# A change to a kernel

A Trainium2 kernel in Tile for eight cores. Each change is traced through the code before it is run; then its result is given, and at the end why.

## The inputs

From the reference program:

~~~python
kernel_name = 'mk_flamingo_gated_d2_seqx_r2_693188'
~~~

The reference program's inputs, by name, type and shape, before any split over the cores:

~~~text
x: bfloat16 [2, 2048, 512]
ctx_768: bfloat16 [2, 128, 384]
g_xattn: bfloat16 [2]
g_ffn: bfloat16 [2]
L0_xattn_Wq: bfloat16 [512, 512]
L0_xattn_bq: bfloat16 [512]
L0_xattn_Wkv: bfloat16 [1024, 384]
L0_xattn_bkv: bfloat16 [1024]
L0_xattn_Wo: bfloat16 [512, 512]
L0_xattn_bo: bfloat16 [512]
L0_ffn_w_router: bfloat16 [512]
L0_ffn_W_qkv: bfloat16 [1536, 512]
L0_ffn_W_out: bfloat16 [512, 512]
L0_ffn_g1: bfloat16 [512]
L0_ffn_g2: bfloat16 [512]
L0_ffn_W1: bfloat16 [1365, 512]
L0_ffn_W2: bfloat16 [1365, 512]
L0_ffn_W3: bfloat16 [512, 1365]
L1_xattn_Wq: bfloat16 [512, 1024]
L1_xattn_Wk: bfloat16 [384, 1024]
L1_xattn_Wv: bfloat16 [384, 1024]
L1_xattn_Wo: bfloat16 [1024, 512]
L1_xattn_bo: bfloat16 [512]
L1_ffn_w1: bfloat16 [2048, 512]
L1_ffn_conv_w: bfloat16 [2048, 1, 3]
L1_ffn_conv_b: bfloat16 [2048]
L1_ffn_w2: bfloat16 [512, 2048]
~~~

## The kernel

This version passes the check below. Parts that the changes do not touch are left out, as marked.

~~~python
import numpy as np
import ml_dtypes
import concourse.bass as bass
from concourse import mybir
from concourse.masks import make_identity
F32, BF = mybir.dt.float32, mybir.dt.bfloat16
ALU = mybir.AluOpType
ACT = mybir.ActivationFunctionType
AX = mybir.AxisListType
GROUP = [list(range(8))]
TINY = 1.2e-38
NEG = -1.0e30
MAGIC = 12582912.0
ALL8 = ("core_a", "core_b", "hbm")
def input_shard_spec():
    return {
        "x": ("core_a", ("core_b", "hbm"), None),
        "ctx_768": ("core_a", None, None),
        "L0_ffn_W_qkv": (ALL8, None),
        "L0_ffn_W_out": (ALL8, None),
        "L1_ffn_w1": (ALL8, None),
        "L1_ffn_w2": (None, ALL8),
    }
def _core_table():
    t = np.zeros((8, 128, 72), np.float32)
    for c in range(8):
        b, r = divmod(c, 4)
        t[c, :, 0] = b == 0
        t[c, :, 1] = b == 1
        for rr in range(4):
            for k in range(4):
                t[c, :, 2 + rr * 4 + k] = TINY if rr < r else 0.0
                t[c, :, 18 + rr * 4 + k] = rr != r
                t[c, :, 34 + rr * 4 + k] = NEG if rr == r else 0.0
        if r > 0:
            t[c, :, 50 + c - 1] = 1.0
        if r < 3:
            t[c, :, 58 + c + 1] = 1.0
        for a in range(2):
            f = a * 91 + np.arange(91)
            t[c, :91, 66 + a] = (f < 169) | (c == 7)
    return t.reshape(8 * 128, 72)
def _causal_table():
    t = np.zeros((8, 128, 256), np.float32)
    for c in range(8):
        q = 64 * (c % 4) + np.arange(128) % 64
        t[c] = np.where(np.arange(256)[None, :] <= q[:, None], 0.0, NEG)
    return t.reshape(8 * 128, 256)
def _const_table():
    ind0 = np.zeros((128, 4, 128), np.float32)
    ind1 = np.zeros((128, 8, 128), np.float32)
    for j in range(4):
        for e in range(4):
            ind0[32 * j + e, e] = -1.0
    for j in range(2):
        for e in range(8):
            ind1[64 * j + e, e] = -1.0
    return np.concatenate([ind0.reshape(128, -1), ind1.reshape(128, -1)], 1).astype(ml_dtypes.bfloat16)
def kernel(tc, ins, outs):
    nc = tc.nc
    ins = {k: v[:] for k, v in ins.items()}
    V, S, G, PE = nc.vector, nc.scalar, nc.gpsimd, nc.tensor
    out = outs[0]
    pid = nc.partition_id()
# ... lines 65 to 67 left out
    with es:
        cp = es.enter_context(tc.sbuf_pool(name="const", bufs=1))
        wk = es.enter_context(tc.sbuf_pool(name="work", bufs=1))
        psA = es.enter_context(tc.psum_pool(name="psA", bufs=2))
        psB = es.enter_context(tc.psum_pool(name="psB", bufs=4))
        def pa(shape, dt=F32):
            return psA.tile(shape, dt, name="pa", tag="A")
        def pb(shape, dt=F32):
            return psB.tile(shape, dt, name="pb", tag="B")
        flip = [0]
        def evac(o, i):
            flip[0] ^= 1
            if flip[0]:
                V.tensor_copy(o, i)
            else:
                S.copy(o, i)
        x_sb = wk.tile([128, 4, 512], BF, name="x_sb", tag="xs")
        nc.sync.dma_start(out=x_sb[:], in_=ins["x"][0].rearrange("(t p) d -> p t d", p=128))
        ctx_sb = cp.tile([128, 384], BF, name="ctx_sb")
        nc.scalar.dma_start(out=ctx_sb[:], in_=ins["ctx_768"][0])
        l0n = wk.tile([128, 7168], BF, name="l0n", tag="A")
        wq0n = l0n[:, 0:2048].rearrange("p (t d) -> p t d", t=4)
        wo0n = l0n[:, 2048:4096].rearrange("p (t d) -> p t d", t=4)
        wkvn = l0n[:, 4096:7168].rearrange("p (t d) -> p t d", t=8)
        nc.sync.dma_start(out=wq0n, in_=ins["L0_xattn_Wq"].rearrange("(t p) d -> p t d", p=128))
        nc.scalar.dma_start(out=wkvn, in_=ins["L0_xattn_Wkv"].rearrange("(t p) d -> p t d", p=128))
        nc.sync.dma_start(out=wo0n, in_=ins["L0_xattn_Wo"].rearrange("(t p) d -> p t d", p=128))
        vec = cp.tile([32, 128], BF, name="vec")
        nc.scalar.dma_start(out=vec[0:4, :], in_=ins["L0_xattn_bq"].rearrange("(t p) -> t p", p=128))
        nc.scalar.dma_start(out=vec[4:8, :], in_=ins["L0_ffn_g1"].rearrange("(t p) -> t p", p=128))
        nc.scalar.dma_start(out=vec[8:12, :], in_=ins["L0_ffn_g2"].rearrange("(t p) -> t p", p=128))
        nc.scalar.dma_start(out=vec[12:28, :], in_=ins["L1_ffn_conv_b"].rearrange("(t p) -> t p", p=128))
        bkv_v = ins["L0_xattn_bkv"].rearrange("(t j k d) -> k t j d", t=4, j=4, k=2)
        nc.scalar.dma_start(out=vec[28:32, :].rearrange("t (j d) -> t j d", j=4), in_=bkv_v[0])
        bv_row = cp.tile([1, 512], BF, name="bv_row")
        nc.scalar.dma_start(out=bv_row[:].rearrange("o (t j d) -> o t j d", t=4, j=4), in_=bkv_v[1].unsqueeze(0))
        bo0 = cp.tile([1, 512], BF, name="bo0")
        nc.scalar.dma_start(out=bo0[:], in_=ins["L0_xattn_bo"].unsqueeze(0))
        bo1 = cp.tile([1, 512], BF, name="bo1")
        nc.scalar.dma_start(out=bo1[:], in_=ins["L1_xattn_bo"].unsqueeze(0))
        cwn = cp.tile([16, 384], BF, name="cwn")
        nc.scalar.dma_start(out=cwn[:], in_=ins["L1_ffn_conv_w"].rearrange("(t p) o k -> t (p o k)", p=128))
        gsb = cp.tile([128, 4], BF, name="gsb")
        nc.scalar.dma_start(out=gsb[:, 0:2], in_=ins["g_xattn"].unsqueeze(0).broadcast_to([128, 2]))
        nc.scalar.dma_start(out=gsb[:, 2:4], in_=ins["g_ffn"].unsqueeze(0).broadcast_to([128, 2]))
        wr_bc = cp.tile([128, 512], BF, name="wr_bc")
        nc.scalar.dma_start(out=wr_bc[:], in_=ins["L0_ffn_w_router"].unsqueeze(0).broadcast_to([128, 512]))
        cst_d = nc.inline_tensor(_const_table(), name="cst_tab")
        cst = cp.tile([128, 1536], BF, name="cst")
        nc.sync.dma_start(out=cst[:], in_=cst_d[:, :])
        ind0 = cst[:, 0:512].rearrange("p (e c) -> p e c", e=4)
        ind1 = cst[:, 512:1536].rearrange("p (e c) -> p e c", e=8)
        tab_d = nc.inline_tensor(_core_table(), name="core_tab")
        tab = cp.tile([128, 72], F32, name="tab")
        nc.sync.dma_start(out=tab[:], in_=tab_d[bass.ds(pid * 128, 128), :])
        cau_d = nc.inline_tensor(_causal_table(), name="causal_tab")
        cau = cp.tile([128, 256], F32, name="cau")
        nc.sync.dma_start(out=cau[:], in_=cau_d[bass.ds(pid * 128, 128), :])
        w12n = wk.tile([128, 2, 1024], BF, name="w12n", tag="x1b")
        w1n = w12n[:, 0, :].rearrange("p (a d) -> p a d", a=2)
        w2n = w12n[:, 1, :].rearrange("p (a d) -> p a d", a=4)
        nc.sync.dma_start(out=w1n, in_=ins["L1_ffn_w1"].rearrange("(t p) d -> p t d", p=128))
        nc.sync.dma_start(out=w2n, in_=ins["L1_ffn_w2"].rearrange("(t p) c -> p t c", p=128))
        n2 = wk.tile([128, 2304], BF, name="n2", tag="att", bufs=2)
        qkvn = n2[0:96, 0:1024].rearrange("p (a d) -> p a d", a=2)
        outn = n2[0:64, 1024:1536]
        f3n = n2[:, 1536:1536 + 728].rearrange("p (t f) -> p t f", t=4)
        n1 = wk.tile([128, 2048], BF, name="n1", tag="att", bufs=2)
        f1n = n1[0:91, 0:1024].rearrange("p (a d) -> p a d", a=2)
        f2n = n1[0:91, 1024:2048].rearrange("p (a d) -> p a d", a=2)
        nc.sync.dma_start(out=qkvn, in_=ins["L0_ffn_W_qkv"].rearrange("(t p) d -> p t d", p=96))
        nc.sync.dma_start(out=outn, in_=ins["L0_ffn_W_out"][:, :])
        f0 = pid * 169
        nc.sync.dma_start(out=f1n, in_=ins["L0_ffn_W1"][bass.ds(f0, 182), :].rearrange("(a p) d -> p a d", p=91))
        nc.sync.dma_start(out=f2n, in_=ins["L0_ffn_W2"][bass.ds(f0, 182), :].rearrange("(a p) d -> p a d", p=91))
        nc.sync.dma_start(out=f3n, in_=ins["L0_ffn_W3"][:, bass.ds(f0, 182)].rearrange("(t p) f -> p t f", p=128))
        wk1 = wk.tile([128, 3, 1024], BF, name="wk1", tag="kvA")
        nc.sync.dma_start(out=wk1[:], in_=ins["L1_xattn_Wk"].rearrange("(t p) e -> p t e", p=128))
        wv1 = wk.tile([128, 3, 1024], BF, name="wv1", tag="kvB")
        nc.sync.dma_start(out=wv1[:], in_=ins["L1_xattn_Wv"].rearrange("(t p) e -> p t e", p=128))
        wqo1 = wk.tile([128, 8192], BF, name="wqo1", tag="E")
        wq1 = wqo1[:, 0:4096].rearrange("p (t e) -> p t e", t=4)
        wo1 = wqo1[:, 4096:8192].rearrange("p (t e) -> p t e", t=8)
        nc.sync.dma_start(out=wq1, in_=ins["L1_xattn_Wq"].rearrange("(t p) e -> p t e", p=128))
        nc.sync.dma_start(out=wo1, in_=ins["L1_xattn_Wo"].rearrange("(t p) e -> p t e", p=128))
        idb = cp.tile([128, 128], BF, name="idb")
        make_identity(nc, idb[:])
        idf = cp.tile([128, 128], F32, name="idf")
        make_identity(nc, idf[:])
        ones = cp.tile([128, 128], BF, name="ones")
        V.memset(ones[:], 1.0)
        onesf = cp.tile([128, 128], F32, name="onesf")
        V.memset(onesf[:], 1.0)
        tri = cp.tile([128, 128], F32, name="tri")
        G.memset(tri[:], 0.0)
        G.affine_select(out=tri[:], in_=tri[:], compare_op=ALU.is_ge, fill=TINY, base=0,
                        pattern=[[-1, 128]], channel_multiplier=1)
        iot = cp.tile([64, 4], F32, name="iot")
        G.iota(iot[:], pattern=[[64, 4]], base=0, channel_multiplier=1, allow_small_or_imprecise_dtypes=True)
        mhalf = cp.tile([128, 64], F32, name="mhalf")
        V.memset(mhalf[:], -0.5)
        mxp = cp.tile([128, 4, 128], BF, name="mxp")
        V.memset(mxp[:], 0.0)
        mxp1 = mxp
        tg = cp.tile([128, 4], F32, name="tg")
        S.activation(tg[:], gsb[:], ACT.Tanh)
        tx0, tx1, tf0, tf1 = (tg[:, i:i + 1] for i in range(4))
        vt_ps = pb([128, 32], BF)
        PE.transpose(vt_ps[:, :], vec[:], idb[0:32, 0:32])
        vt = cp.tile([128, 32], F32, name="vt")
        V.tensor_copy(vt[:], vt_ps[:, :])
        bqT, g1T, g2T, cbT, bkT = vt[:, 0:4], vt[:, 4:8], vt[:, 8:12], vt[:, 12:28], vt[:, 28:32]
        cwT_ps = pb([128, 3, 16], BF)
        for k in range(3):
            PE.transpose(cwT_ps[:, k, :], cwn[:].rearrange("t (p k) -> t k p", k=3)[:, k, :], idb[0:16, 0:16])
        cwT = cp.tile([128, 3, 16], F32, name="cwT")
        V.tensor_copy(cwT[:], cwT_ps[:])
        def rstd_of(var_ap, shape, eps, name):
            t = wk.tile(shape, F32, name=name)
            G.tensor_scalar(t[:], var_ap, eps, None, ALU.add)
            r = wk.tile(shape, F32, name=name + "r")
            G.tensor_tensor(r[:], t[:], mhalf[0:shape[0], 0:shape[1]], ALU.pow)
            return r
        def stats(xt, P, n, name):
            st = wk.tile([P, n, 6], F32, name=name + "st")
            mv = wk.tile([P, n, 2], F32, name=name + "mv")
            for t in range(n):
                V.bn_stats(st[:, t, :], xt[:, t, :])
                V.bn_aggr(mv[:, t, :], st[:, t, :])
            return mv
        def to_T(src, n, name):
            dst = wk.tile([128, 4, n * 128], BF, name=name, tag="uT")
            for t in range(n):
                p = pb([128, 4, 128], BF)
                for d in range(4):
                    PE.transpose(p[:, d, :], src[:, t, d * 128:(d + 1) * 128], idb[:])
                evac(dst[:, :, t * 128:(t + 1) * 128], p[:])
            return dst
        l0t = wk.tile([128, 7168], BF, name="l0t", tag="C")
        def wT(src, nrow, ncol, dst):
            for r in range(0, nrow, 2):
                nn = min(2, nrow - r)
                p = pb([128, ncol, nn * 128], BF)
                for i in range(nn):
                    for c in range(ncol):
                        PE.transpose(p[:, c, i * 128:(i + 1) * 128], src[:, r + i, c * 128:(c + 1) * 128], idb[:])
                evac(dst[:, :, r * 128:(r + nn) * 128], p[:])
            return dst
        mv0 = stats(x_sb, 128, 4, "ln0")
        r0 = rstd_of(mv0[:, :, 1], [128, 4], 1e-5, "ln0e")
        u0 = wk.tile([128, 4, 512], BF, name="u0", tag="ub")
# ... lines 219 to 221 left out
        for c in range(3):
            PE.transpose(cT_ps[:, c, :], ctx_sb[:, c * 128:(c + 1) * 128], idb[:])
        cT = cp.tile([128, 3, 128], BF, name="cT")
        evac(cT[:], cT_ps[:])
        wq0T = wT(wq0n, 4, 4, l0t[:, 0:2048].rearrange("p (t d) -> p t d", t=4))
        kvv = l0t[:, 4096:7168].rearrange("p (c k e) -> p c k e", c=3, k=2)
        for r in range(0, 8, 2):
            p = pb([128, 3, 256], BF)
            for i in range(2):
                for c in range(3):
                    PE.transpose(p[:, c, i * 128:(i + 1) * 128], wkvn[:, r + i, c * 128:(c + 1) * 128], idb[:])
            pv4 = p[:].rearrange("p c (h k d) -> p c h k d", h=4, k=2)
            for k in range(2):
                evac(kvv[:, :, k, r * 64:r * 64 + 128].rearrange("p c (h d) -> p c h d", h=4), pv4[:, :, :, k, :])
        u0T = to_T(u0, 4, "u0T")
        wo0T = wT(wo0n, 4, 4, l0t[:, 2048:4096].rearrange("p (t d) -> p t d", t=4))
        sc0 = float(1.0 / np.sqrt(32.0))
        kT0 = wk.tile([128, 4, 128], BF, name="kT0")
        for e in range(4):
            p = pb([128, 128])
            for c in range(3):
                PE.matmul(p[:, :], lhsT=kvv[:, c, 0, e * 128:(e + 1) * 128], rhs=cT[:, c, :], start=c == 0, stop=c == 2)
            V.tensor_scalar(kT0[:, e, :], p[:, :], bkT[:, e:e + 1], None, ALU.add)
        v0 = wk.tile([128, 512], BF, name="v0")
        p = pb([128, 512])
        for c in range(3):
            PE.matmul(p[:, :], lhsT=cT[:, c, :], rhs=kvv[:, c, 1, :],
                      start=c == 0, stop=False)
        PE.matmul(p[:, :], lhsT=ones[0:1, :], rhs=bv_row[:], start=False, stop=True)
        evac(v0[:], p[:, :])
        qT0 = [wk.tile([128, 512], BF, name="qT0", tag="qo", bufs=10) for _ in range(4)]
        for e in range(4):
            p = pb([128, 512])
            for d in range(4):
                PE.matmul(p[:, :], lhsT=wq0T[:, d, e * 128:(e + 1) * 128], rhs=u0T[:, d, :], start=d == 0, stop=d == 3)
            V.tensor_scalar(qT0[e][:], p[:, :], bqT[:, e:e + 1], sc0, ALU.add, ALU.mult)
        def exchange(o, i, how, pat, stream=None):
            with tc.collective(replica_groups=GROUP, shared_outs=[o], sems=1, stream=stream) as cc:
                inc = cc.remote_dma_broadcast_einops(o, i, remote_sem=cc.sems[0], **{how: pat})
                cc.wait_inc(cc.sems[0], inc, acquire=[o])
        wqo = wk.tile([128, 8192], BF, name="wqo", tag="B")
        wqkvT = wqo[:, 0:6144].rearrange("p (t c) -> p t c", t=4)
        woutT = wqo[:, 6144:8192].rearrange("p (t c) -> p t c", t=4)
        fw2T = wk.tile([128, 4, 1456], BF, name="fw2T", tag="D")
        fw3T = wk.tile([91, 16, 512], BF, name="fw3T", tag="A")
        fw1T = wk.tile([128, 4, 1456], BF, name="fw1T", tag="C")
        shr = wk.tile([128, 768 + 256 + 728 * 2 + 1024], BF, name="shr", tag="m4b")
# ... lines 269 to 304 left out
        wsum = wk.tile([128, 2], F32, name="wsum")
        V.tensor_reduce(wsum[:, 0:1], w1n, AX.XY, ALU.add, apply_absolute_value=True)
        V.tensor_reduce(wsum[:, 1:2], w2n, AX.XY, ALU.add, apply_absolute_value=True)
        wsa = wk.tile([128, 8, 2], F32, name="wsa")
        exchange(wsa[:], wsum[:], "repeat", "R p f -> S p R f", stream="q")
        ws2 = wk.tile([128, 2], F32, name="ws2")
        V.reduce_sum(ws2[:], wsa[:].rearrange("p r f -> p f r"), AX.X)
        p = pb([128, 2])
        PE.matmul(p[:, :], lhsT=onesf[:], rhs=ws2[:], start=True, stop=True)
        sw = cp.tile([128, 2], F32, name="sw")
        V.tensor_scalar(sw[:], p[:, :], 1.0 / (2048 * 512), 1e-5, ALU.mult, ALU.max)
        isw = wk.tile([128, 2], F32, name="isw")
        V.reciprocal(isw[:], sw[:])
        wqs = [wk.tile([128, 1024], BF, name="wqb0", tag="f512", bufs=3), wk.tile([128, 1024], BF, name="wqb1", tag="M2")]
        for k in range(2):
            for hf in range(2):
                a = wk.tile([128, 512], F32, name="wqa", tag="rc", bufs=2)
                sl_ = slice(hf * 512, (hf + 1) * 512)
                G.tensor_scalar(a[:], w12n[:, k, sl_], isw[:, k:k + 1], MAGIC, ALU.mult, ALU.add)
                G.tensor_scalar(a[:], a[:], MAGIC, 1.0, ALU.subtract, ALU.min)
                G.tensor_scalar(wqs[k][:, sl_], a[:], -1.0, None, ALU.max)
        s_w1 = wk.tile([128, 4, 256], BF, name="s_w1")
        p = pb([128, 4, 256], BF)
        for d in range(4):
            for a in range(2):
                PE.transpose(p[:, d, a * 128:(a + 1) * 128], wqs[0][:, a * 512 + d * 128:a * 512 + (d + 1) * 128], idb[:])
        evac(s_w1[:], p[:])
        s_w2 = wk.tile([128, 2, 512], BF, name="s_w2")
        p = pb([128, 2, 512], BF)
        for c in range(2):
            for d in range(4):
                PE.transpose(p[:, c, d * 128:(d + 1) * 128], wqs[1][:, d * 256 + c * 128:d * 256 + (c + 1) * 128], idb[:])
        evac(s_w2[:], p[:])
        def attention(qT, kT, v, dh, ind, mxt, name):
            nj, ne = 128 // dh, 16 * dh // 128
            maxT = wk.tile([128, 512], BF, name=name + "maxT", tag="maxT")
            pm = pb([128, 512], BF)
            jj = max(1, nj // 2)
            for t in range(4):
                for jh in range(0, nj, jj):
                    p = pa([128, jj, ne, 128])
                    for j in range(jh, jh + jj):
                        for e in range(ne):
                            PE.matmul(p[:, j - jh, e, :], lhsT=qT[e][j * dh:(j + 1) * dh, t * 128:(t + 1) * 128],
                                      rhs=kT[j * dh:(j + 1) * dh, e, :], start=True, stop=True)
                    V.reduce_max(mxt[:, t, :].rearrange("p (j r) -> p j r", j=nj)[:, jh:jh + jj, 0:ne], p[:], AX.X)
                PE.transpose(pm[:, t * 128:(t + 1) * 128], mxt[:, t, :], idb[:])
            evac(maxT[:], pm[:, :])
            oT = []
            for e in range(ne):
                att = wk.tile([128, nj, 512], BF, name=name + "att", tag="att", bufs=2)
                for jh in range(0, nj, 2):
                    p = pa([128, 2, 512])
                    for j in range(jh, jh + 2):
                        js = slice(j * dh, (j + 1) * dh)
                        PE.matmul(p[:, j - jh, :], lhsT=kT[js, e, :], rhs=qT[e][js, :], start=True, stop=False)
                        PE.matmul(p[:, j - jh, :], lhsT=ind[js, e, :], rhs=maxT[js, :], start=False, stop=True)
                    S.activation(att[:, jh:jh + 2, :], p[:], ACT.Exp)
                po = pb([128, 512])
                ps = pb([128, 512])
                for j in range(nj):
                    js = slice(j * dh, (j + 1) * dh)
                    h = e * nj + j
                    PE.matmul(po[js, :], lhsT=v[:, h * dh:(h + 1) * dh], rhs=att[:, j, :], start=True, stop=True)
                    PE.matmul(ps[js, :], lhsT=ones[:, 0:dh], rhs=att[:, j, :], start=True, stop=True)
                rc = wk.tile([128, 512], F32, name=name + "rc", tag="rc", bufs=2)
                V.reciprocal(rc[:], ps[:, :])
                o = wk.tile([128, 512], BF, name=name + "oT", tag="qo", bufs=10)
                V.tensor_tensor(o[:], po[:, :], rc[:], ALU.mult)
                oT.append(o)
            return oT
        oT0 = attention(qT0, kT0, v0, 32, ind0, mxp, "a0")
        x1 = cp.tile([128, 4, 512], F32, name="x1")
        for t in range(4):
            p = pb([128, 512])
            for e in range(4):
                PE.matmul(p[:, :], lhsT=oT0[e][:, t * 128:(t + 1) * 128], rhs=wo0T[:, e, :], start=e == 0, stop=False)
            PE.matmul(p[:, :], lhsT=ones[0:1, :], rhs=bo0[:], start=False, stop=True)
            V.scalar_tensor_tensor(x1[:, t, :], p[:, :], tx0, x_sb[:, t, :], ALU.mult, ALU.add)
        x1b = wk.tile([128, 4, 512], BF, name="x1b", tag="x1b")
        S.copy(x1b[:], x1[:])
        sc1 = 0.125
        kT1 = cp.tile([128, 8, 128], BF, name="kT1")
        for ee in range(2):
            p = pb([128, 4, 128])
            for i in range(4):
                e = ee * 4 + i
                for c in range(3):
                    PE.matmul(p[:, i, :], lhsT=wk1[:, c, e * 128:(e + 1) * 128], rhs=cT[:, c, :], start=c == 0, stop=c == 2)
            evac(kT1[:, ee * 4:ee * 4 + 4, :], p[:])
        v1 = cp.tile([128, 1, 1024], BF, name="v1")
        for k in range(2):
            p = pb([128, 512])
            for c in range(3):
                PE.matmul(p[:, :], lhsT=cT[:, c, :], rhs=wv1[:, c, k * 512:(k + 1) * 512], start=c == 0, stop=c == 2)
            evac(v1[:, 0, k * 512:(k + 1) * 512], p[:, :])
        mv1 = stats(x1, 128, 4, "ln1")
        r1 = rstd_of(mv1[:, :, 1], [128, 4], 1e-5, "ln1e")
        sown = cp.tile([128, 4], F32, name="sown")
        x2 = x1
        for t in range(4):
            u1 = wk.tile([128, 512], F32, name="u1", tag="f512", bufs=3)
            V.tensor_scalar(u1[:], x1[:, t, :], mv1[:, t, 0:1], r1[:, t:t + 1], ALU.subtract, ALU.mult)
            jk = wk.tile([128, 512], F32, name="jk", tag="f512", bufs=3)
            V.tensor_tensor_reduce(jk[:], u1[:], wr_bc[:], 1.0, 0.0, ALU.mult, ALU.add, sown[:, t:t + 1])
            V.scalar_tensor_tensor(x2[:, t, :], u1[:], tf0, x1[:, t, :], ALU.mult, ALU.add)
        sall = cp.tile([128, 8, 4], F32, name="sall")
        exchange(sall[:], sown[:], "repeat", "R p f -> S p R f")
        sj = wk.tile([128, 16], F32, name="sj")
        V.tensor_copy(sj[:].rearrange("p (r t) -> p r t", r=4), sall[:, bass.ds(b4, 4), :])
        V.tensor_tensor(sj[:], sj[:], tab[:, 18:34], ALU.mult)
        V.tensor_tensor(sj[:], sj[:], tab[:, 34:50], ALU.add)
        sb_ps = pb([128, 512])
        for t in range(4):
            PE.transpose(sb_ps[:, t * 128:(t + 1) * 128], sown[:, t:t + 1].to_broadcast([128, 128]), idf[:])
        s_bc = wk.tile([128, 512], F32, name="s_bc", tag="sbc")
        V.tensor_copy(s_bc[:], sb_ps[:, :])
        rk = pb([128, 512])
        for t in range(4):
            M = wk.tile([128, 512], BF, name="M", tag="M", bufs=3)
# ... lines 425 to 431 left out
        for k in range(16):
            M = wk.tile([128, 512], BF, name="M", tag="M", bufs=3)
            V.tensor_scalar(M[:], s_bc[:], sj[:, k:k + 1], tab[:, 2 + k:3 + k], ALU.subtract, ALU.is_lt)
            PE.matmul(rk[:, :], lhsT=ones[:], rhs=M[:], start=False, stop=k == 15)
        PT = cp.tile([64, 4, 512], BF, name="PT")
# ... lines 437 to 442 left out
        P = wk.tile([128, 4, 256], BF, name="P", tag="P")
        evac(P[:].rearrange("p t (g s) -> p t g s", g=4), Pp[:])
        sel = wk.tile([128, 4], F32, name="sel")
        V.reduce_max(sel[:], P[:], AX.X)
        snd = wk.tile([128, 8, 4, 64], BF, name="snd", tag="kvB")
# ... lines 448 to 456 left out
        rcv = wk.tile([128, 8, 4, 64], BF, name="rcv", tag="m4b")
# ... lines 458 to 462 left out
        x1s = wk.tile([64, 1, 512], F32, name="x1s")
# ... lines 464 to 466 left out
        us = wk.tile([64, 512], F32, name="us")
        V.tensor_scalar(us[:], x1s[:, 0, :], mvs[:, 0, 0:1], rs[:], ALU.subtract, ALU.mult)
        def ms_of(src, name):
            st = wk.tile([64, 6], F32, name=name + "st")
            mv = wk.tile([64, 2], F32, name=name + "mv")
            V.bn_stats(st[:], src)
            V.bn_aggr(mv[:], st[:])
            m2 = wk.tile([64, 1], F32, name=name + "m2")
            V.scalar_tensor_tensor(m2[:], mv[:, 0:1], mv[:, 0:1], mv[:, 1:2], ALU.mult, ALU.add)
            return rstd_of(m2[:], [64, 1], 1e-6, name + "e")
        def small_T(src, name, gT=None):
            p = pb([128, 4, 64], BF)
            for d in range(4):
                PE.transpose(p[:, d, :], src[:, d * 128:(d + 1) * 128], idb[0:64, 0:64])
            dst = wk.tile([128, 4, 64], BF, name=name)
            if gT is None:
                V.tensor_copy(dst[:], p[:])
            else:
                V.tensor_tensor(dst[:], p[:], gT.unsqueeze(2).to_broadcast([128, 4, 64]), ALU.mult)
            return dst
        rr1 = ms_of(us[:], "rm1")
        hs1 = wk.tile([64, 512], BF, name="hs1", tag="hs")
        V.tensor_scalar(hs1[:], us[:], rr1[:], None, ALU.mult)
        hT = small_T(hs1, "hT", g1T)
        hall = wk.tile([128, 8, 256], BF, name="hall", tag="kvB")
        exchange(hall[:], hT[:].rearrange("p d s -> p (d s)"), "repeat", "R p f -> S p R f")
        hb = wk.tile([128, 4, 4, 64], BF, name="hb", tag="hb")
        V.tensor_copy(hb[:].rearrange("p d r s -> p r d s"), hall[:, bass.ds(b4, 4), :].rearrange("p r (d s) -> p r d s", d=4))
        hbv = hb[:].rearrange("p d r s -> p d (r s)")
        qTm = wk.tile([128, 4, 64], BF, name="qTm")
# ... lines 497 to 501 left out
        kvm = wk.tile([128, 2, 1024], BF, name="kvm", tag="xs")
        kTm = kvm[:, 0, :].rearrange("p (e k) -> p e k", e=4)
        vm = kvm[:, 1, :].rearrange("p (k e) -> p k e", k=2)
# ... lines 505 to 516 left out
        sm = wk.tile([128, 8, 256], F32, name="sm", tag="kvA")
        mm = wk.tile([128, 8], F32, name="mm")
        for jh in range(2):
# ... lines 520 to 528 left out
        pm = wk.tile([128, 8, 256], BF, name="pm", tag="kvB")
        ssum = wk.tile([128, 8], F32, name="ssum")
        for i in range(8):
            S.activation(pm[:, i, :], sm[:, i, :], ACT.Exp, bias=mm[:, i:i + 1], accum_out=ssum[:, i:i + 1])
        rsum = wk.tile([128, 8], F32, name="rsum")
        V.reciprocal(rsum[:], ssum[:])
        pmT = wk.tile([128, 2, 8, 128], BF, name="pmT", tag="m4b")
        for k in range(2):
            p = pb([128, 8, 128], BF)
            for i in range(8):
                PE.transpose(p[:, i, :], pm[:, i, k * 128:(k + 1) * 128], idb[:])
            evac(pmT[:, k], p[:])
        def pv_out(pT, nk, v, dh, rsm, woT, ne, name, bias=None):
            nj = 128 // dh
            npr = 8 // nj
            po = pb([128, npr, nj, dh])
            for j in range(nj):
                for pr in range(npr):
                    for hh in range(2):
                        h = (2 * pr + hh) * nj + j
                        for k in range(nk):
                            PE.matmul(po[64 * hh:64 * hh + 64, pr, j, :], lhsT=pT[:, k, j * npr + pr, 64 * hh:64 * hh + 64],
                                      rhs=v[:, k, h * dh:(h + 1) * dh], start=k == 0, stop=k == nk - 1)
            on = wk.tile([128, npr, nj, dh], BF, name=name + "on")
            V.tensor_tensor(on[:], po[:], rsm[:].rearrange("p (j r) -> p r j", j=nj).unsqueeze(3).to_broadcast([128, npr, nj, dh]), ALU.mult)
            pt = pb([128, npr, 128], BF)
            for pr in range(npr):
                PE.transpose(pt[:, pr, :], on[:, pr].rearrange("p j d -> p (j d)"), idb[:])
            oT = wk.tile([128, ne, 64], BF, name=name + "oT_s")
            V.tensor_copy(oT[:], pt[:].rearrange("p r (h q) -> p (r h) q", h=2))
            y = pb([64, 512])
            for e in range(ne):
                PE.matmul(y[:, :], lhsT=oT[:, e, :], rhs=woT[:, e, :], start=e == 0, stop=(e == ne - 1 and bias is None))
            if bias is not None:
                PE.matmul(y[:, :], lhsT=ones[0:1, 0:64], rhs=bias[:], start=False, stop=True)
            return y
        xa = pv_out(pmT, 2, vm, 32, rsum, woutT, 4, "m")
        rr = wk.tile([64, 512], F32, name="rr")
        V.tensor_tensor(rr[:], xa[:, :], us[:], ALU.add)
        rr2 = ms_of(rr[:], "rm2")
        hs2 = wk.tile([64, 512], BF, name="hs2", tag="hs")
        V.tensor_scalar(hs2[:], rr[:], rr2[:], None, ALU.mult)
        h2T = small_T(hs2, "h2T", g2T)
        gT = wk.tile([91, 16, 64], BF, name="gT", tag="sbc")
        for hf in range(2):
            p1 = pb([91, 8, 64])
            p2 = pb([91, 8, 64])
            for i in range(8):
                f = hf * 8 + i
                for d in range(4):
                    PE.matmul(p1[:, i, :], lhsT=fw1T[:, d, f * 91:(f + 1) * 91], rhs=h2T[:, d, :], start=d == 0, stop=d == 3)
                for d in range(4):
                    PE.matmul(p2[:, i, :], lhsT=fw2T[:, d, f * 91:(f + 1) * 91], rhs=h2T[:, d, :], start=d == 0, stop=d == 3)
            th = wk.tile([91, 8, 64], F32, name="th", tag="f512", bufs=3)
            S.activation(th[:], p1[:], ACT.Tanh, scale=0.5)
            sl = wk.tile([91, 8, 64], F32, name="sl", tag="f512", bufs=3)
# ... lines 585 to 592 left out
        dl = us
        V.tensor_tensor(dl[:], rr[:], us[:], ALU.subtract)
        V.tensor_scalar(dl[:], dl[:], tg[0:64, 2:3], None, ALU.mult)
        w1qT = wk.tile([128, 4, 2048], BF, name="w1qT", tag="B")
        w2qT = wk.tile([128, 16, 512], BF, name="w2qT", tag="C")
# ... lines 598 to 604 left out
        u2 = wk.tile([128, 4, 512], BF, name="u2", tag="ub")
        for t in range(4):
            V.tensor_scalar(u2[:, t, :], x2[:, t, :], mv2[:, t, 0:1], r2[:, t:t + 1], ALU.subtract, ALU.mult)
        u2T = to_T(u2, 4, "u2T")
        qT1 = [wk.tile([128, 512], BF, name="qT1", tag="qo", bufs=10) for _ in range(8)]
        for e in range(8):
            p = pb([128, 512])
            for d in range(4):
                PE.matmul(p[:, :], lhsT=wq1[:, d, e * 128:(e + 1) * 128], rhs=u2T[:, d, :], start=d == 0, stop=d == 3)
            if e % 2:
                V.tensor_scalar(qT1[e][:], p[:, :], sc1, None, ALU.mult)
            else:
                S.mul(qT1[e][:], p[:, :], sc1)
        oT1 = attention(qT1, kT1, v1[:, 0, :], 64, ind1, mxp1, "a1")
        cf = wk.tile([128, 4], F32, name="cf")
        V.tensor_scalar(cf[:], sel[:], -1.0, 1.0, ALU.mult, ALU.add)
        V.tensor_scalar(cf[:], cf[:], tx1, None, ALU.mult)
        for t in range(4):
            p = pb([128, 512])
            for e in range(8):
                PE.matmul(p[:, :], lhsT=oT1[e][:, t * 128:(t + 1) * 128], rhs=wo1[:, e, :], start=e == 0, stop=False)
            PE.matmul(p[:, :], lhsT=ones[0:1, :], rhs=bo1[:], start=False, stop=True)
            V.scalar_tensor_tensor(x2[:, t, :], p[:, :], cf[:, t:t + 1], x2[:, t, :], ALU.mult, ALU.add)
        mvs2 = stats(x2s, 64, 1, "lns2")
        rs2 = rstd_of(mvs2[:, :, 1], [64, 1], 1e-5, "lns2e")
        u2s = wk.tile([64, 512], BF, name="u2s", tag="hs")
        V.tensor_scalar(u2s[:], x2s[:, 0, :], mvs2[:, 0, 0:1], rs2[:], ALU.subtract, ALU.mult)
        u2sT = small_T(u2s, "u2sT")
        p = pb([128, 8, 64])
        for e in range(8):
            for d in range(4):
                PE.matmul(p[:, e, :], lhsT=wq1[:, d, e * 128:(e + 1) * 128], rhs=u2sT[:, d, :], start=d == 0, stop=d == 3)
        qTs = wk.tile([128, 8, 64], BF, name="qTs")
        V.tensor_scalar(qTs[:], p[:], sc1, None, ALU.mult)
        p = pa([128, 2, 4, 128])
        for j in range(2):
            for e in range(8):
                hh, pr = e % 2, e // 2
                js = slice(j * 64, (j + 1) * 64)
                PE.matmul(p[64 * hh:64 * hh + 64, j, pr, :], lhsT=qTs[js, e, :], rhs=kT1[js, e, :], start=True, stop=True)
        mms = wk.tile([128, 8], F32, name="mms")
        pv8 = p[:].rearrange("p j r k -> p (j r) k")
        V.reduce_max(mms[:], pv8, AX.X)
        sms = wk.tile([128, 8, 128], F32, name="sms", tag="m4b")
        V.tensor_tensor(sms[:], pv8, mms[:].unsqueeze(2).to_broadcast([128, 8, 128]), ALU.subtract)
        pms = wk.tile([128, 8, 128], BF, name="pms", tag="hb")
        S.activation(pms[:], sms[:], ACT.Exp)
        sss = wk.tile([128, 8], F32, name="sss")
        V.reduce_sum(sss[:], pms[:], AX.X)
        rss = wk.tile([128, 8], F32, name="rss")
        V.reciprocal(rss[:], sss[:])
        p = pb([128, 8, 128], BF)
        for i in range(8):
            PE.transpose(p[:, i, :], pms[:, i, :], idb[:])
        pmsT = wk.tile([128, 1, 8, 128], BF, name="pmsT", tag="P")
        evac(pmsT[:, 0], p[:])
        ys = pv_out(pmsT, 1, v1, 64, rss, wo1, 8, "s", bias=bo1)
        dlb = wk.tile([64, 512], BF, name="dlb", tag="hs")
        V.scalar_tensor_tensor(dlb[:], ys[:, :], tg[0:64, 1:2], dl[:], ALU.mult, ALU.add)
        dall = wk.tile([64, 8, 512], BF, name="dall", tag="kvA")
        exchange(dall[:], dlb[:], "repeat", "R p f -> S p R f")
        db = wk.tile([64, 4, 512], BF, name="db", tag="x1b")
        V.tensor_copy(db[:], dall[:, bass.ds(b4, 4), :])
        mv3 = wk.tile([128, 4, 2], F32, name="mv3")
        xq = wk.tile([128, 4, 512], BF, name="xq", tag="ub")
        x3 = x2
        for t in (0, 3, 1, 2):
            p = pb([128, 512])
            for g in range(4):
                PE.matmul(p[:, :], lhsT=PT[:, g, t * 128:(t + 1) * 128], rhs=db[:, g, :], start=g == 0, stop=g == 3)
            V.tensor_tensor(x3[:, t, :], p[:, :], x2[:, t, :], ALU.add)
            st = wk.tile([128, 6], F32, name="st3", tag="st3", bufs=2)
            V.bn_stats(st[:], x3[:, t, :])
            V.bn_aggr(mv3[:, t, :], st[:])
            r3 = rstd_of(mv3[:, t, 1:2], [128, 1], 1e-5, f"ln3e{t}")
            xc = wk.tile([128, 512], F32, name="xc", tag="f512", bufs=3)
            V.tensor_scalar(xc[:], x3[:, t, :], mv3[:, t, 0:1], r3[:], ALU.subtract, ALU.mult)
            am = wk.tile([128, 2], F32, name="am", tag="am", bufs=4)
# ... lines 683 to 688 left out
        hsd = wk.tile([128, 4, 2], BF, name="hsd")
        V.tensor_copy(hsd[:, :, 0:1], xqT[:, :, 0:1])
        V.tensor_copy(hsd[:, :, 1:2], xqT[:, :, 511:512])
        hal = wk.tile([128, 8, 8], BF, name="hal")
        exchange(hal[:], hsd[:].rearrange("p d e -> p (d e)"), "repeat", "R p f -> S p R f")
        xh = wk.tile([128, 4, 2], BF, name="xh")
        hv = hal[:].rearrange("p r (d e) -> p d e r", e=2)
        for side, col in ((0, 50), (1, 58)):
            hm = wk.tile([128, 4, 8], F32, name="hm", tag="hm", bufs=2)
            V.tensor_tensor(hm[:], hv[:, :, 1 - side, :], tab[:, col:col + 8].unsqueeze(1).to_broadcast([128, 4, 8]), ALU.mult)
            hr = wk.tile([128, 4], F32, name="hr", tag="hr", bufs=2)
            V.reduce_sum(hr[:], hm[:], AX.X)
            V.tensor_copy(xh[:, :, side], hr[:])
        dg = wk.tile([128, 16, 3, 128], BF, name="dg", tag="D")
# ... lines 703 to 705 left out
        hsb = wk.tile([128, 16, 514], BF, name="hsb", tag="A")
# ... lines 707 to 716 left out
        ssb = wk.tile([128, 16, 512], BF, name="ssb", tag="E")
        mxa = wk.tile([128, 512], BF, name="mxa", tag="M", bufs=3)
        mna = wk.tile([128, 512], BF, name="mna", tag="M", bufs=3)
# ... lines 720 to 734 left out
        a2 = wk.tile([128, 4], F32, name="a2")
        V.reduce_max(a2[:], p[:], AX.X)
        inv2 = wk.tile([128, 4], F32, name="inv2")
        V.tensor_scalar(inv2[:], a2[:], 1e-5, 1.0 / 127.0, ALU.max, ALU.mult)
        sc2 = wk.tile([128, 4], F32, name="sc2")
# ... lines 740 to 743 left out
        scb = wk.tile([128, 512], F32, name="scb", tag="sbc")
        V.tensor_copy(scb[:], p[:, :])
        al = wk.tile([128, 4], F32, name="al")
        V.tensor_scalar(al[:], inv2[:], sw[:, 1:2], tf1, ALU.mult, ALU.mult)
        q2 = ssb
        for c in range(16):
            qf = wk.tile([128, 512], F32, name="qf", tag="f512", bufs=3)
            (G if c % 3 == 2 else V).tensor_tensor(qf[:], ssb[:, c, :], scb[:], ALU.mult)
            V.tensor_scalar(q2[:, c, :], qf[:], MAGIC, MAGIC, ALU.add, ALU.subtract)
        outb = wk.tile([128, 4, 512], BF, name="outb", tag="xs")
        oga = wk.tile([128, 2, 8, 512], BF, name="oga", tag="A")
# ... lines 755 to 764 left out
~~~

## The check

Each version is built for the chip and then run in the instruction-level simulator with its race detector on. The run must end, and the outputs must be finite and agree with the reference within bounds. A version can fail by a data race, a semaphore race, a deadlock, NaN or inf, wrong values, a read of memory that it has not written, or a refusal by the build. The simulator fills memory that was never written with NaN and refuses most reads of bytes that still belong to an earlier tile. Tile gives a tile its slot at its first write; tiles of one tag take their slots in the order in which the code first writes them, while other ready work may be reordered; a deadlock over slots is found when the kernel is built. The race detector takes semaphore waits and drains, with what follows from them, as order. Queue order serves between TensorE's matmuls and transposes, except in the row-tile case below; on another engine it does not order a compute instruction's write after an earlier compute instruction's read, whatever the distance. It also counts as data races, when nothing orders them, two engines on one PSUM bank and 32-partition quadrant, reads included; two matmuls from different row tiles of one tiling mode into one bank and quadrant; and two Pool instructions in which different Q7 cores both read or both write the same 16 partitions, the cores being counted from each operand's start partition. A wait on an engine's compute instruction covers its earlier compute instructions. Most reads of SBUF or PSUM bytes last written under another tensor's name are refused, padding included.

## Change 1, to the kernel above

~~~diff
--- before.py
+++ after.py
@@ -92,6 +92,17 @@
         nc.sync.dma_start(out=wq0n, in_=ins["L0_xattn_Wq"].rearrange("(t p) d -> p t d", p=128))
         nc.scalar.dma_start(out=wkvn, in_=ins["L0_xattn_Wkv"].rearrange("(t p) d -> p t d", p=128))
         nc.sync.dma_start(out=wo0n, in_=ins["L0_xattn_Wo"].rearrange("(t p) d -> p t d", p=128))
+        cst_d = nc.inline_tensor(_const_table(), name="cst_tab")
+        cst = cp.tile([128, 1536], BF, name="cst")
+        nc.sync.dma_start(out=cst[:], in_=cst_d[:, :])
+        ind0 = cst[:, 0:512].rearrange("p (e c) -> p e c", e=4)
+        ind1 = cst[:, 512:1536].rearrange("p (e c) -> p e c", e=8)
+        tab_d = nc.inline_tensor(_core_table(), name="core_tab")
+        tab = cp.tile([128, 72], F32, name="tab")
+        nc.sync.dma_start(out=tab[:], in_=tab_d[bass.ds(pid * 128, 128), :])
+        cau_d = nc.inline_tensor(_causal_table(), name="causal_tab")
+        cau = cp.tile([128, 256], F32, name="cau")
+        nc.sync.dma_start(out=cau[:], in_=cau_d[bass.ds(pid * 128, 128), :])
         vec = cp.tile([32, 128], BF, name="vec")
         nc.scalar.dma_start(out=vec[0:4, :], in_=ins["L0_xattn_bq"].rearrange("(t p) -> t p", p=128))
         nc.scalar.dma_start(out=vec[4:8, :], in_=ins["L0_ffn_g1"].rearrange("(t p) -> t p", p=128))
@@ -112,17 +123,6 @@
         nc.scalar.dma_start(out=gsb[:, 2:4], in_=ins["g_ffn"].unsqueeze(0).broadcast_to([128, 2]))
         wr_bc = cp.tile([128, 512], BF, name="wr_bc")
         nc.scalar.dma_start(out=wr_bc[:], in_=ins["L0_ffn_w_router"].unsqueeze(0).broadcast_to([128, 512]))
-        cst_d = nc.inline_tensor(_const_table(), name="cst_tab")
-        cst = cp.tile([128, 1536], BF, name="cst")
-        nc.sync.dma_start(out=cst[:], in_=cst_d[:, :])
-        ind0 = cst[:, 0:512].rearrange("p (e c) -> p e c", e=4)
-        ind1 = cst[:, 512:1536].rearrange("p (e c) -> p e c", e=8)
-        tab_d = nc.inline_tensor(_core_table(), name="core_tab")
-        tab = cp.tile([128, 72], F32, name="tab")
-        nc.sync.dma_start(out=tab[:], in_=tab_d[bass.ds(pid * 128, 128), :])
-        cau_d = nc.inline_tensor(_causal_table(), name="causal_tab")
-        cau = cp.tile([128, 256], F32, name="cau")
-        nc.sync.dma_start(out=cau[:], in_=cau_d[bass.ds(pid * 128, 128), :])
         w12n = wk.tile([128, 2, 1024], BF, name="w12n", tag="x1b")
         w1n = w12n[:, 0, :].rearrange("p (a d) -> p a d", a=2)
         w2n = w12n[:, 1, :].rearrange("p (a d) -> p a d", a=4)
@@ -169,19 +169,6 @@
         mxp = cp.tile([128, 4, 128], BF, name="mxp")
         V.memset(mxp[:], 0.0)
         mxp1 = mxp
-        tg = cp.tile([128, 4], F32, name="tg")
-        S.activation(tg[:], gsb[:], ACT.Tanh)
-        tx0, tx1, tf0, tf1 = (tg[:, i:i + 1] for i in range(4))
-        vt_ps = pb([128, 32], BF)
-        PE.transpose(vt_ps[:, :], vec[:], idb[0:32, 0:32])
-        vt = cp.tile([128, 32], F32, name="vt")
-        V.tensor_copy(vt[:], vt_ps[:, :])
-        bqT, g1T, g2T, cbT, bkT = vt[:, 0:4], vt[:, 4:8], vt[:, 8:12], vt[:, 12:28], vt[:, 28:32]
-        cwT_ps = pb([128, 3, 16], BF)
-        for k in range(3):
-            PE.transpose(cwT_ps[:, k, :], cwn[:].rearrange("t (p k) -> t k p", k=3)[:, k, :], idb[0:16, 0:16])
-        cwT = cp.tile([128, 3, 16], F32, name="cwT")
-        V.tensor_copy(cwT[:], cwT_ps[:])
         def rstd_of(var_ap, shape, eps, name):
             t = wk.tile(shape, F32, name=name)
             G.tensor_scalar(t[:], var_ap, eps, None, ALU.add)
@@ -235,6 +222,19 @@
                 evac(kvv[:, :, k, r * 64:r * 64 + 128].rearrange("p c (h d) -> p c h d", h=4), pv4[:, :, :, k, :])
         u0T = to_T(u0, 4, "u0T")
         wo0T = wT(wo0n, 4, 4, l0t[:, 2048:4096].rearrange("p (t d) -> p t d", t=4))
+        tg = cp.tile([128, 4], F32, name="tg")
+        S.activation(tg[:], gsb[:], ACT.Tanh)
+        tx0, tx1, tf0, tf1 = (tg[:, i:i + 1] for i in range(4))
+        vt_ps = pb([128, 32], BF)
+        PE.transpose(vt_ps[:, :], vec[:], idb[0:32, 0:32])
+        vt = cp.tile([128, 32], F32, name="vt")
+        V.tensor_copy(vt[:], vt_ps[:, :])
+        bqT, g1T, g2T, cbT, bkT = vt[:, 0:4], vt[:, 4:8], vt[:, 8:12], vt[:, 12:28], vt[:, 28:32]
+        cwT_ps = pb([128, 3, 16], BF)
+        for k in range(3):
+            PE.transpose(cwT_ps[:, k, :], cwn[:].rearrange("t (p k) -> t k p", k=3)[:, k, :], idb[0:16, 0:16])
+        cwT = cp.tile([128, 3, 16], F32, name="cwT")
+        V.tensor_copy(cwT[:], cwT_ps[:])
         sc0 = float(1.0 / np.sqrt(32.0))
         kT0 = wk.tile([128, 4, 128], BF, name="kT0")
         for e in range(4):
@@ -242,14 +242,15 @@
             for c in range(3):
                 PE.matmul(p[:, :], lhsT=kvv[:, c, 0, e * 128:(e + 1) * 128], rhs=cT[:, c, :], start=c == 0, stop=c == 2)
             V.tensor_scalar(kT0[:, e, :], p[:, :], bkT[:, e:e + 1], None, ALU.add)
-        v0 = wk.tile([128, 512], BF, name="v0")
+        v0 = wk.tile([128, 16, 33], BF, name="v0")
+        V.memset(v0[:, :, 32:33], 1.0)
         p = pb([128, 512])
         for c in range(3):
             PE.matmul(p[:, :], lhsT=cT[:, c, :], rhs=kvv[:, c, 1, :],
                       start=c == 0, stop=False)
         PE.matmul(p[:, :], lhsT=ones[0:1, :], rhs=bv_row[:], start=False, stop=True)
-        evac(v0[:], p[:, :])
-        qT0 = [wk.tile([128, 512], BF, name="qT0", tag="qo", bufs=10) for _ in range(4)]
+        evac(v0[:, :, 0:32], p[:, :].rearrange("p (h d) -> p h d", h=16))
+        qT0 = [wk.tile([128, 512], BF, name="qT0", tag="qo", bufs=8) for _ in range(4)]
         for e in range(4):
             p = pb([128, 512])
             for d in range(4):
@@ -313,16 +314,14 @@
         PE.matmul(p[:, :], lhsT=onesf[:], rhs=ws2[:], start=True, stop=True)
         sw = cp.tile([128, 2], F32, name="sw")
         V.tensor_scalar(sw[:], p[:, :], 1.0 / (2048 * 512), 1e-5, ALU.mult, ALU.max)
-        isw = wk.tile([128, 2], F32, name="isw")
-        V.reciprocal(isw[:], sw[:])
+        hsw = wk.tile([128, 2, 2], F32, name="hsw")
+        V.tensor_scalar(hsw[:, 0, :], sw[:], 0.5, None, ALU.mult)
+        V.tensor_scalar(hsw[:, 1, :], sw[:], -0.5, None, ALU.mult)
         wqs = [wk.tile([128, 1024], BF, name="wqb0", tag="f512", bufs=3), wk.tile([128, 1024], BF, name="wqb1", tag="M2")]
         for k in range(2):
-            for hf in range(2):
-                a = wk.tile([128, 512], F32, name="wqa", tag="rc", bufs=2)
-                sl_ = slice(hf * 512, (hf + 1) * 512)
-                G.tensor_scalar(a[:], w12n[:, k, sl_], isw[:, k:k + 1], MAGIC, ALU.mult, ALU.add)
-                G.tensor_scalar(a[:], a[:], MAGIC, 1.0, ALU.subtract, ALU.min)
-                G.tensor_scalar(wqs[k][:, sl_], a[:], -1.0, None, ALU.max)
+            a = wk.tile([128, 1024], BF, name="wqa", tag="f512", bufs=3)
+            V.tensor_scalar(a[:], w12n[:, k, :], hsw[:, 1, k:k + 1], None, ALU.is_lt)
+            V.scalar_tensor_tensor(wqs[k][:], w12n[:, k, :], hsw[:, 0, k:k + 1], a[:], ALU.is_gt, ALU.subtract)
         s_w1 = wk.tile([128, 4, 256], BF, name="s_w1")
         p = pb([128, 4, 256], BF)
         for d in range(4):
@@ -351,27 +350,32 @@
                 PE.transpose(pm[:, t * 128:(t + 1) * 128], mxt[:, t, :], idb[:])
             evac(maxT[:], pm[:, :])
             oT = []
-            for e in range(ne):
-                att = wk.tile([128, nj, 512], BF, name=name + "att", tag="att", bufs=2)
-                for jh in range(0, nj, 2):
+            gc = 4 * dh // 128
+            for g in range(4):
+                att = wk.tile([128, 4, 512], BF, name=name + "att", tag="att", bufs=2)
+                for i0 in range(0, 4, 2):
                     p = pa([128, 2, 512])
-                    for j in range(jh, jh + 2):
+                    for i in range(2):
+                        e, j = divmod(g * 4 + i0 + i, nj)
                         js = slice(j * dh, (j + 1) * dh)
-                        PE.matmul(p[:, j - jh, :], lhsT=kT[js, e, :], rhs=qT[e][js, :], start=True, stop=False)
-                        PE.matmul(p[:, j - jh, :], lhsT=ind[js, e, :], rhs=maxT[js, :], start=False, stop=True)
-                    S.activation(att[:, jh:jh + 2, :], p[:], ACT.Exp)
-                po = pb([128, 512])
-                ps = pb([128, 512])
-                for j in range(nj):
-                    js = slice(j * dh, (j + 1) * dh)
-                    h = e * nj + j
-                    PE.matmul(po[js, :], lhsT=v[:, h * dh:(h + 1) * dh], rhs=att[:, j, :], start=True, stop=True)
-                    PE.matmul(ps[js, :], lhsT=ones[:, 0:dh], rhs=att[:, j, :], start=True, stop=True)
-                rc = wk.tile([128, 512], F32, name=name + "rc", tag="rc", bufs=2)
-                V.reciprocal(rc[:], ps[:, :])
-                o = wk.tile([128, 512], BF, name=name + "oT", tag="qo", bufs=10)
-                V.tensor_tensor(o[:], po[:, :], rc[:], ALU.mult)
-                oT.append(o)
+                        PE.matmul(p[:, i, :], lhsT=kT[js, e, :], rhs=qT[e][js, :], start=True, stop=False)
+                        PE.matmul(p[:, i, :], lhsT=ind[js, e, :], rhs=maxT[js, :], start=False, stop=True)
+                    S.activation(att[:, i0:i0 + 2, :], p[:], ACT.Exp)
+                pt = pb([128, gc, 512], BF)
+                for t in range(4):
+                    po = pb([128, 4, dh + 1])
+                    for i in range(4):
+                        PE.matmul(po[:, i, :], lhsT=att[:, i, t * 128:(t + 1) * 128], rhs=v[:, g * 4 + i, :], start=True, stop=True)
+                    rc = wk.tile([128, 4, 1], F32, name=name + "rc", tag="rc4", bufs=3)
+                    V.reciprocal(rc[:], po[:, :, dh:dh + 1])
+                    on = wk.tile([128, 4, dh], BF, name=name + "on", tag="on", bufs=3)
+                    V.tensor_tensor(on[:], po[:, :, 0:dh], rc[:].to_broadcast([128, 4, dh]), ALU.mult)
+                    of = on[:].rearrange("p h d -> p (h d)")
+                    for c in range(gc):
+                        PE.transpose(pt[:, c, t * 128:(t + 1) * 128], of[:, c * 128:(c + 1) * 128], idb[:])
+                o = wk.tile([128, gc, 512], BF, name=name + "oT", tag=name + "oT", bufs=4)
+                S.copy(o[:], pt[:])
+                oT += [o[:, c, :] for c in range(gc)]
             return oT
         oT0 = attention(qT0, kT0, v0, 32, ind0, mxp, "a0")
         x1 = cp.tile([128, 4, 512], F32, name="x1")
@@ -392,12 +396,13 @@
                 for c in range(3):
                     PE.matmul(p[:, i, :], lhsT=wk1[:, c, e * 128:(e + 1) * 128], rhs=cT[:, c, :], start=c == 0, stop=c == 2)
             evac(kT1[:, ee * 4:ee * 4 + 4, :], p[:])
-        v1 = cp.tile([128, 1, 1024], BF, name="v1")
+        v1 = cp.tile([128, 16, 65], BF, name="v1")
+        V.memset(v1[:, :, 64:65], 1.0)
         for k in range(2):
             p = pb([128, 512])
             for c in range(3):
                 PE.matmul(p[:, :], lhsT=cT[:, c, :], rhs=wv1[:, c, k * 512:(k + 1) * 512], start=c == 0, stop=c == 2)
-            evac(v1[:, 0, k * 512:(k + 1) * 512], p[:, :])
+            evac(v1[:, k * 8:k * 8 + 8, 0:64], p[:, :].rearrange("p (h d) -> p h d", h=8))
         mv1 = stats(x1, 128, 4, "ln1")
         r1 = rstd_of(mv1[:, :, 1], [128, 4], 1e-5, "ln1e")
         sown = cp.tile([128, 4], F32, name="sown")
@@ -548,7 +553,7 @@
                         h = (2 * pr + hh) * nj + j
                         for k in range(nk):
                             PE.matmul(po[64 * hh:64 * hh + 64, pr, j, :], lhsT=pT[:, k, j * npr + pr, 64 * hh:64 * hh + 64],
-                                      rhs=v[:, k, h * dh:(h + 1) * dh], start=k == 0, stop=k == nk - 1)
+                                      rhs=v(k, h), start=k == 0, stop=k == nk - 1)
             on = wk.tile([128, npr, nj, dh], BF, name=name + "on")
             V.tensor_tensor(on[:], po[:], rsm[:].rearrange("p (j r) -> p r j", j=nj).unsqueeze(3).to_broadcast([128, npr, nj, dh]), ALU.mult)
             pt = pb([128, npr, 128], BF)
@@ -562,7 +567,7 @@
             if bias is not None:
                 PE.matmul(y[:, :], lhsT=ones[0:1, 0:64], rhs=bias[:], start=False, stop=True)
             return y
-        xa = pv_out(pmT, 2, vm, 32, rsum, woutT, 4, "m")
+        xa = pv_out(pmT, 2, lambda k, h: vm[:, k, h * 32:(h + 1) * 32], 32, rsum, woutT, 4, "m")
         rr = wk.tile([64, 512], F32, name="rr")
         V.tensor_tensor(rr[:], xa[:, :], us[:], ALU.add)
         rr2 = ms_of(rr[:], "rm2")
@@ -606,7 +611,7 @@
         for t in range(4):
             V.tensor_scalar(u2[:, t, :], x2[:, t, :], mv2[:, t, 0:1], r2[:, t:t + 1], ALU.subtract, ALU.mult)
         u2T = to_T(u2, 4, "u2T")
-        qT1 = [wk.tile([128, 512], BF, name="qT1", tag="qo", bufs=10) for _ in range(8)]
+        qT1 = [wk.tile([128, 512], BF, name="qT1", tag="qo", bufs=8) for _ in range(8)]
         for e in range(8):
             p = pb([128, 512])
             for d in range(4):
@@ -615,7 +620,7 @@
                 V.tensor_scalar(qT1[e][:], p[:, :], sc1, None, ALU.mult)
             else:
                 S.mul(qT1[e][:], p[:, :], sc1)
-        oT1 = attention(qT1, kT1, v1[:, 0, :], 64, ind1, mxp1, "a1")
+        oT1 = attention(qT1, kT1, v1, 64, ind1, mxp1, "a1")
         cf = wk.tile([128, 4], F32, name="cf")
         V.tensor_scalar(cf[:], sel[:], -1.0, 1.0, ALU.mult, ALU.add)
         V.tensor_scalar(cf[:], cf[:], tx1, None, ALU.mult)
@@ -658,7 +663,7 @@
             PE.transpose(p[:, i, :], pms[:, i, :], idb[:])
         pmsT = wk.tile([128, 1, 8, 128], BF, name="pmsT", tag="P")
         evac(pmsT[:, 0], p[:])
-        ys = pv_out(pmsT, 1, v1, 64, rss, wo1, 8, "s", bias=bo1)
+        ys = pv_out(pmsT, 1, lambda k, h: v1[:, h, 0:64], 64, rss, wo1, 8, "s", bias=bo1)
         dlb = wk.tile([64, 512], BF, name="dlb", tag="hs")
         V.scalar_tensor_tensor(dlb[:], ys[:, :], tg[0:64, 1:2], dl[:], ALU.mult, ALU.add)
         dall = wk.tile([64, 8, 512], BF, name="dall", tag="kvA")
~~~

### Trace

1. The diff in order.
   - The `cst`, `tab` and `cau` loads move above the `vec` loads.
   - The block for `tg`, `vt` and `cwT` moves from before `rstd_of` to after `wo0T`.
   - `v0` becomes [128,16,33] and `v1` [128,16,65], each with a ones column.
   - `qT0`/`qT1` go from `bufs=10` to 8 under tag `qo`.
   - The ternary quantisation uses `hsw` and two Vector instructions per k; `wqa` moves from tag `rc` to `f512`.
   - `attention` is rebuilt with `pt`, `po` and tags `rc4` (3), `on` (3), `a0oT` and `a1oT` (4 each).
   - `pv_out` takes a callable `v`.

2. Moved loads. The sync queue keeps its sequence: `wo0n`, `cst`, `tab`, `cau`, `w12n`. `pid` is set above. The tile names and written bytes are the same, so this closes.

3. Moved transposes. Is `bqT` or `bkT` read before its new place? The first printed read is `bkT[:, e:e + 1]` in the `kT0` loop, below it; `tx0` and `g1T` are read later still. Lines 219 to 221 are left out. `vt_ps` and `cwT_ps` each take a B slot and are copied out at once. Closed on the printed lines.

4. Ones columns. `V.memset(v0[:, :, 32:33], 1.0)` writes column 32 of every head, and the `evac` writes 0:32. All 33 columns are therefore written under `v0` before the matmuls. For `v1`, k=0 fills heads 0..7, k=1 heads 8..15, and column 64 is memset. `v1[:, h, 0:64]` in `pv_out` gives the [128,64] operand that the old slice gave. The largest odd step is 65 bf16, so each start is a multiple of 2 bytes, which the element-alignment rule allows.

5. Ternary values. `a = w < -0.5*sw`, then `(w > 0.5*sw) - a`, which gives +1, 0 or -1. The old form rounded w/sw to even and clipped: at exactly 0.5 it gave 0, and `is_gt` also gives 0. The scalars `hsw[:, 0, k:k+1]` are [128,1] fp32. Tag `f512` is first written as a(k=0), `wqb0`, a(k=1): three slots of 2048 bytes for three tiles. The second `wqs` tile is under `M2`. No cycle arises.

6. Attention scores, dh=32: nj=4, so `divmod(g*4+i0+i, 4)` gives e=g, j=i0+i. At g=0, i0=0 the matmuls read partitions 0:32 into bank 0 and 32:64 into bank 1 of `p`; at g=3, i0=2 j is 2 and 3. For dh=64, nj=2: g=1, i0=2 gives e=3, j=0 and 1. Do two row tiles meet in one bank? `p[:, i, :]` is 512 fp32, one bank, and both of its matmuls use the same `js`. They do not.

7. Value product. `att[:, i, t*128:...]` is keys by queries, and `v[:, g*4+i, :]` keys by dh+1, so `po[:, i, :]` is queries by dh+1 with the sum in the last column. `po` takes 528 or 1040 bytes, one bank. Each of the four matmuls has `start=True`; that clears bits and no data, as the Trainium skill's PSUM page states, and none accumulates afterwards. `reciprocal` reads [128,4,1] into `rc`; the multiply has one PSUM input and one SBUF input, which Vector may take.

8. Can the B slots deadlock? First writes run po0, pt, po1, po2, po3. With four slots po3 takes the one po0 leaves after its multiply, which needs no later write. `pt` is freed by `S.copy` after the last transpose. At dh=64, `pt` is 2·512·2 = 2048 bytes, exactly a bank. No cycle.

9. Output order. For dh=32 the transpose puts i·32+d on partitions, the old j·32+d. For dh=64 chunk c holds heads 4g+2c and 4g+2c+1, so list index 2g+c equals e. The projections read the same rows.

10. Slots of `qo`: four `qT0`, then eight `qT1`. The last four reuse slots of `qT0`, whose readers ended in the first attention. Closed.

11. Space. The growth: `a0oT` 4·1024 = 4096, `a1oT` 4·2048 = 8192, `on` 3·512 = 1536, `rc4` about 96, ones columns 64; less `rc` 4096 and two `qo` slots 2048. Net about +7.8 KB, not small. Does the printed total fit?
    - Constants: ctx 768, vec 256, three rows 3072, cwn 768, wr_bc 1024, cst 3072, tab 288, cau 1024, idb, idf, ones, onesf, tri and mhalf 2304, mxp 1024, vt and cwT 320, cT 768, x1 8192, kT1 2048, v1 2080, PT 4096: 31104.
    - Work tags: xs 4096, A 16448 (`hsb`), C 16384, x1b 4096, att 9216, kvA 8192, kvB 6144, E 16384, uT 4096, ub 4096, B 16384, D 12288, m4b 7008, qo 8192, f512 6144, M2 2048, maxT 1024, sbc 2048, M 3072, P 2048, hb 2048, hs 1024: 152480.
    - Untagged work tiles: kT0 1024, v0 1056, s_w1 and s_w2 4096, x1s, us and rr 6144, hT, h2T, u2sT and qTm 2048, qTs 1024, pv_out's four 3072: 18464.
    - New tags: 12288 + 1536 + 96 = 13920.

12. The sum is 31104 + 152480 + 18464 + 13920 = 215968 bytes, before the many small statistics tiles and whatever the left-out lines add. The Trainium skill's SBUF page gives 224 KiB less 16 KiB of descriptor scratch, about 208 KiB = 212992 bytes. Taking away the growth gives 208128, which fits with some 4.8 KB for the small and unseen tiles. With it, the printed tiles alone are about 3 KB over.

13. Weighing. The arithmetic, operand order and slot order of the new attention hold. The place that does not close is space: `name + "oT"` gives two separate tags of four slots, where the old outputs shared `qo`. Each tag keeps its own slots, so the first attention's 4096 bytes are not lent to the second. If the usable size is the stated 208 KiB, allocation is refused before anything runs. The remaining doubt is the exact limit the builder applies.

Verdict before the run: the build refuses it (chance of passing: 27 in 100).

### Result

The version was refused by the build.

~~~text
ValueError: Not enough space for pool "work" with 183.21875 kb per partition, max_allocated=0 in MemoryType.SB. There was 177.1875 kb per partition left
Pool allocated at kernel.py:83
~~~

## Trying a fix

Steps 11 to 13 found it: pool "work" asks 183.21875 KB where 177.1875 KB is left, 6176 bytes too much. `tag=name + "oT"` reserves 12288 bytes. Sharing one tag saves only 4096; chunks in the eight `qo` slots, free by then, save all 12288.

~~~diff
--- before.py
+++ after.py
@@ -374,7 +374,8 @@
                     for c in range(gc):
                         PE.transpose(pt[:, c, t * 128:(t + 1) * 128], of[:, c * 128:(c + 1) * 128], idb[:])
-                o = wk.tile([128, gc, 512], BF, name=name + "oT", tag=name + "oT", bufs=4)
-                S.copy(o[:], pt[:])
-                oT += [o[:, c, :] for c in range(gc)]
+                for c in range(gc):
+                    o = wk.tile([128, 512], BF, name=name + "oT", tag="qo", bufs=8)
+                    S.copy(o[:], pt[:, c, :])
+                    oT.append(o)
             return oT
         oT0 = attention(qT0, kT0, v0, 32, ind0, mxp, "a0")
~~~

Work falls to 171.21875 KB, about 6 KB below the limit. The new risk is slot order in `qo`: with dh=64 the chunks of group g need slots of `qT1[2g]` and `qT1[2g + 1]`, whose last score reads precede that group's value product, so no cycle forms. `pt` waits only for those reads. The refusal came before any run, so a hidden race or a fault resting on left-out lines remains the main doubt. Chance of passing: 85 in 100.

The patched version passed the check.

The run confirms that the space fits and that no slot cycle arises in `qo`; the patched version was not run on a chip. The patch cures the fault for the check by lowering the real need. It gives up the separate output slots and, at dh=64, the single copy per group. In the forecast, "`pt` waits only for those reads" is false: `S.copy` also waits for the transposes into `pt`. The words "free by then" are too wide: at dh=64 the slots of `qT1` come free group by group, not all eight before the first chunk.

## Why change 1 failed

The deciding rule is that a pool must fit as a whole in what the pools before it leave, and that, without `offset=`, only tiles of one tag share slots. Before the change each attention's outputs lay under `qo`, beside the queries, in ten slots, only two more than the eight that `qT1` fills. The net growth of 7808 bytes puts the earlier pool at about 179808 bytes, which fitted.

On a chip. The build refuses this version, so no program exists and nothing reaches a chip.

The trace in hindsight. The verdict was right. Steps 11 and 12 decided it, and their sums hold when recounted. The work part of the printed total, 184864 bytes, lies 2752 below what the pool asked for, which the small and left-out tiles account for. The 2976 bytes over in step 12 were therefore a lower bound.

The doubt in step 13 about "the exact limit the builder applies" is settled. The space left to the pool and the 31104 bytes of printed constants make about 207.6 KB, and the small constants bring that close to the stated 208 KB.

Step 13 also named the cure in effect, since the old outputs shared `qo`. The patched version returns them there with the eight slots that the change chose, so step 10 now has four outputs of the first attention in that tag as well. Their printed readers, the `x1` projections, come before the `qT1` writes. Steps 3 and 10 leaned on left-out lines for other readers.

To carry over. When a rewrite gives a per-call tag such as `name + "oT"` to outputs that formerly shared one tag, add the slots of every call in bytes and set the pool against the space left, counting the small tiles as well.
